# A change to a kernel

A Trainium2 kernel in raw Bass. Each change is traced through the code before it is run; then its result is given, and at the end why.

## The inputs

From the reference program:

~~~python
kernel_name = 'mk_xattn_seq_d4_seqx_r8_913f70'
~~~

The reference program's inputs, by name, type and shape:

~~~text
x: float32 [4, 512, 128]
ctx_2048: float32 [4, 77, 256]
mask_S_fk1: float32 [512]
mask_S_fk0: float32 [512]
L0_xattn_Wq: float32 [128, 1024]
L0_xattn_Wk: float32 [256, 1024]
L0_xattn_Wv: float32 [256, 1024]
L0_xattn_Wo: float32 [1024, 128]
L0_xattn_bo: float32 [128]
L0_xattn_token_indices_A: int32 [2]
L0_xattn_token_indices_B: int32 [2]
L1_xattn_wq: float32 [128, 128]
L1_xattn_wk: float32 [256, 32]
L1_xattn_wv: float32 [256, 32]
L1_xattn_wo: float32 [128, 128]
L1_xattn_norm_w: float32 [128]
L2_xattn_Wq: float32 [128, 1024]
L2_xattn_Wk: float32 [256, 1024]
L2_xattn_Wv: float32 [256, 1024]
L2_xattn_Wo: float32 [1024, 128]
L2_xattn_bo: float32 [128]
L2_xattn_token_indices_A: int32 [2]
L2_xattn_token_indices_B: int32 [2]
L3_xattn_Wq: float32 [128, 1024]
L3_xattn_Wk: float32 [256, 1024]
L3_xattn_Wv: float32 [256, 1024]
L3_xattn_Wo: float32 [1024, 128]
L3_xattn_bo: float32 [128]
L3_xattn_token_indices_A: int32 [2]
L3_xattn_token_indices_B: int32 [2]
~~~

## The kernel

This version passes the check below. Parts that the changes do not touch are left out, as marked.

~~~python
from contextlib import ExitStack
import concourse.bass as bass
from concourse import mybir
F32 = mybir.dt.float32
F32R = mybir.dt.float32r
I32 = mybir.dt.int32
ALU = mybir.AluOpType
ACT = mybir.ActivationFunctionType
AX = mybir.AxisListType
LAYERS = 4
BATCH, SEQ, C = 4, 512, 128
KEYS, CTX = 77, 256
HEADS, HDIM = 16, 64
INNER = HEADS * HDIM
P = 128
TILES = BATCH * SEQ // P
TPB = SEQ // P
HK = HEADS * KEYS
BK = BATCH * KEYS
CHUNKS = [(c * P, min(P, HK - c * P)) for c in range((HK + P - 1) // P)]
QUADS = [CHUNKS[0:4], CHUNKS[4:8], CHUNKS[8:10]]
NQ = len(QUADS)
HPB = 4
HALF = 2 * HPB
OUT_PARTS = [(0, 3), (3, 6), (6, 8), (8, 10)]
# ... lines 26 to 34 stand in the diff
def now(*steps):
    return [(step, n, 0) for step, n in steps]
def ahead(*steps):
    return [(step, n, 1) for step, n in steps]
def tile_step(s, *beside):
    steps = [("scores", s + 3)] if s + 3 < TILES else []
    steps += [("normalise", s + 1)] if 0 <= s + 1 < TILES else []
    steps += [("shift", s + 3)] if s + 3 < TILES else []
    steps += [("exp", s + 2)] if 0 <= s + 2 < TILES else []
    steps += [("residual", s // TPB - 2)] if s >= 8 and s % TPB == 0 else []
    steps += list(beside)
    steps += [("turn", s)] if s >= 0 else []
    steps += [("output", s - TPB)] if s >= TPB else []
    steps += [("split", s // TPB - 2)] if s >= 8 and s % TPB == 1 else []
    return steps
BESIDE = {-3: [("w", 0), ("v", 2), ("w", 1)], -2: [("v", 3), ("w", 2), ("v", 4)], -1: [("w", 3), ("v", 5), ("w", 4)],
          0: [("v", 6), ("w", 5)], 1: [("v", 7), ("w", 6)], 2: [("w", 7)], 3: [("vw", 0)], 4: [("vw", 1)], 5: [("vw", 2)],
# ... lines 52 to 75 stand in the diff
    ("output", 15), ("residual", 3), ("final", 3))
def build(nc, x, ctx, wq, wk, wv, wo, vectors, idx, ranks, out):
    with ExitStack() as stack:
        def sb(name, shape, dt=F32):
            return stack.enter_context(nc.sbuf_tensor(name, shape, dt))
        def lent(name, shape, dt=F32):
            with nc.sbuf_tensor(name, shape, dt) as tensor:
                return tensor
# ... lines 84 to 93 stand in the diff
        xT_lo = sb("xT_lo", [P, BATCH, SEQ], F32R)
        ones = sb("ones", [P, 1])
        halfs = sb("halfs", [P, TILES])
# ... lines 97 to 130 stand in the diff
            for n in shape:
                size *= n
            at = used[0]
            used[0] += size
            flat = pT[0:KEYS, 1].rearrange("p c n -> p (c n)")[:, at:at + size]
            if len(shape) == 1:
                return flat
            names = "abc"[:len(shape)]
            return flat.rearrange(f"p ({' '.join(names)}) -> p {' '.join(names)}", **dict(zip(names, shape)))
        side_bias = sb("side_bias", [P, 2, TPB])
        in_place = sb("in_place", [P, LAYERS, 2, MARKED])
        bias_a = sb("bias_a", [P, TPB, MARKED])
        bias = sb("bias", [P, TPB, MARKED])
# ... lines 144 to 154 left out
        marked = scratch(LAYERS)
        plain = scratch(LAYERS)
        slot = scratch(3, LAYERS)
        sides = scratch(LAYERS, 2, P)
        order = sb("order", [KEYS, LAYERS, KEYS])
        s_idx = sem("s_idx")
        s_const = sem("s_const")
        s_ctx = sem("s_ctx")
        s_x = sem("s_x")
        s_wq, s_wk, s_wv, s_wo = sem("s_wq"), sem("s_wk"), sem("s_wv"), sem("s_wo")
# ... lines 165 to 171 stand in the diff
        s_ind_mm = sem("s_ind_mm")
        s_ind = sem("s_ind")
        s_bias = sem("s_bias")
        s_biased = sem("s_biased")
        s_xT_mm, s_xT_act = sem("s_xT_mm"), sem("s_xT_act")
        s_xhi, s_xlo = sem("s_xhi"), sem("s_xlo")
# ... lines 178 to 188 stand in the diff
        s_vw_mm, s_vw = sem("s_vw_mm"), sem("s_vw")
        s_scores = sem("s_scores")
        s_max = sem("s_max")
        s_shift = sem("s_shift")
        s_exp, s_sum, s_rec, s_prob = sem("s_exp"), sem("s_sum"), sem("s_rec"), sem("s_prob")
# ... lines 194 to 204 left out
        def by_batch(bank):
            return bank[:, 0:BK].rearrange("p (b k) -> p b k", k=KEYS)
        def half_banks(h):
            return ps[:, 2 * h:2 * h + 2, 0:HPB * KEYS].rearrange("p a (h k) -> p a h k", k=KEYS)
        def columns(w, i):
            return w[i // 2][:, :, i % 2 * (INNER // 2):(i % 2 + 1) * (INNER // 2)]
        def walk(schedule, l, does):
            for step, n, later in schedule:
                if step in does:
# ... lines 214 to 226 stand in the diff
            sp.dma_start(vectors_sb[:], vectors).then_inc(s_const, 16)
# ... lines 228 to 238 stand in the diff
                sp.dma_start(out_dram[:, TPB * b:TPB * (b + 1)], x_sb[:, TPB * b:TPB * (b + 1)]).then_inc(s_stored, 16)
            sp.wait_ge(s_stored, 16 * BATCH)
        @block.tensor
        def _(pe):
            pe.wait_ge(s_idx, 32)
            pe.wait_ge(s_marked, 1)
            nc.tensor.matmul(ps[0:KEYS, 4, 0:LAYERS], before_sb, marked, start=True, stop=True)
            nc.tensor.matmul(ps[0:KEYS, 4, LAYERS:2 * LAYERS], upto_sb, marked,
                             start=True, stop=True).then_inc(s_cum_mm, 1)
            def marks(_, n):
                for l in range(LAYERS):
                    for side in range(2):
                        at = (2 * l + side) * MARKED
# ... lines 252 to 270 stand in the diff
                for kc in range(KC):
                    for b in range(BATCH):
                        mm = nc.tensor.matmul(ps[:, 2 + kc, b * KEYS:(b + 1) * KEYS], ctx_sb[:, b, kc * P:(kc + 1) * P],
                                              order[:, l], start=True, stop=True)
                    mm.then_inc(s_ctx_mm, 1)
# ... lines 276 to 281 stand in the diff
                for j in range(TPB):
                    mm = nc.tensor.transpose(ps[:, X_BANKS[b % 2], j * P:(j + 1) * P], x_sb[:, TPB * b + j], ident_sb)
                mm.then_inc(s_xT_mm, 1)
            def context_product(bank, c, hi, lo):
                passes = [(w[:, kc, c * P:(c + 1) * P], context[:, kc])
                          for kc in range(KC) for w, context in ((hi, ctx_hi), (hi, ctx_lo), (lo, ctx_hi))]
                for n, (w, context) in enumerate(passes):
# ... lines 289 to 303 stand in the diff
                if c >= 1:
                    pe.wait_ge(s_v, l * PAIRS + c)
                elif first(l):
                    pe.wait_ge(s_xT_act, BATCH)
                else:
# ... lines 309 to 323 stand in the diff
                    pe.wait_ge(s_mlo, l * HEADS + HEADS - 1)
                pe.wait_ge(s_v, l * PAIRS + (c + 1))
                for i in range(2):
                    r, h = HDIM * i, 2 * c + i
                    if h >= 2:
                        pe.wait_ge(s_w, l * HEADS + (h - 1))
                    for tile, pair in W_BEFORE.items():
                        if pair == c and tile >= 1:
                            pe.wait_ge(s_pT, l * (NQ * TILES) + (NQ * (tile - 1) + i + 1))
# ... lines 333 to 342 stand in the diff
                                          start=True, stop=True)
                mm.then_inc(s_norm_mm, 1)
            def vw_turn(l, b):
                if b == 0:
                    pe.wait_ge(s_w, l * HEADS + HEADS)
                flat = vwT[:, b].rearrange("p h k -> p (h k)")
                for q, quad in enumerate(QUADS):
                    pe.wait_ge(s_pT, l * (NQ * TILES) + (NQ * (VW_TILE + b - 1) + q + 1))
                    for i, (at, n) in enumerate(quad):
                        mm = nc.tensor.transpose(ps[0:n, TURN_BANK + q, i * P:(i + 1) * P], flat[:, at:at + n],
                                                 ident_sb)
                    mm.then_inc(s_vw_mm, 1)
            def scores(l, t):
                b, j = t // TPB, t % TPB
                if t == 0:
                    pe.wait_ge(s_mlo, l * HEADS + HEADS)
# ... lines 359 to 361 left out
                for half in range(2):
                    if t >= 1:
                        pe.wait_ge(s_shift, l * (2 * TILES) + (2 * t + half - 1))
                    for i in range(2):
                        n, h0 = 2 * half + i, HALF * half + HPB * i
                        bank = ps[:, n, 0:HPB * KEYS]
                        cols_hi = m_hi[:, b, h0:h0 + HPB].rearrange("p h k -> p (h k)")
                        cols_lo = m_lo[:, b, h0:h0 + HPB].rearrange("p h k -> p (h k)")
                        nc.tensor.matmul(bank, hi, cols_hi, start=True, stop=False)
                        nc.tensor.matmul(bank, hi, cols_lo, start=False, stop=False)
                        mm = nc.tensor.matmul(bank, lo, cols_hi, start=False, stop=True)
                    mm.then_inc(s_scores, 1)
            def turn(l, t):
                pe.wait_ge(s_prob, l * TILES + (t + 1))
                for q, quad in enumerate(QUADS):
                    n = NQ * t + q
# ... lines 378 to 391 stand in the diff
                    mm.then_inc(s_pT_mm, 1)
            def output(l, part):
                b = part // TPB
                if part % TPB == 0:
                    pe.wait_ge(s_pT, l * (NQ * TILES) + NQ * TPB * (b + 1))
                    if b == 0:
                        pe.wait_ge(s_v, l * PAIRS + PAIRS)
                    else:
                        pe.wait_ge(s_biased_out, l * BATCH + b)
                for c in range(*OUT_PARTS[part % TPB]):
                    rows = CHUNKS[c][1]
                    mm = nc.tensor.matmul(ps[:, OUT_BANK], vw[0:rows, b, c], pT[0:rows, b % 2, c],
                                          start=(c == 0), stop=(c == len(CHUNKS) - 1))
                if part % TPB == TPB - 1:
                    mm.then_inc(s_out, 1)
            def final(l, b):
                pe.wait_ge(s_resid, LAYERS * BATCH - BATCH + b + 1)
                pe.wait_ge(s_shift, LAYERS * 2 * TILES)
# ... lines 410 to 416 stand in the diff
            act.dma_start(ranks_sb, ranks).then_inc(s_idx, 16)
            act.dma_start(ctx_sb[:], ctx.rearrange("b k d -> k b d")).then_inc(s_ctx, 16)
            def turn_x(_, b):
                act.wait_ge(s_xT_mm, b + 1)
                nc.scalar.copy(xT[:, b], ps[:, X_BANKS[b % 2]]).then_inc(s_xT_act, 1)
# ... lines 422 to 437 stand in the diff
                act.wait_ge(s_resid, l * BATCH + (b + 1))
                nc.scalar.copy(xT_hi[:, b], xT[:, b]).then_inc(s_xhi, 1)
# ... lines 440 to 460 stand in the diff
                    nc.scalar.copy(vwT[:, :, h], by_batch(ps[:, TURN_BANK + h % 2])).then_inc(s_w, 1)
            def keep_vw(l, b):
                for q in range(NQ):
                    act.wait_ge(s_vw_mm, l * (NQ * BATCH) + (NQ * b + q + 1))
                    copy_quad(nc.scalar.copy, vw[:, b], q, ps[:, TURN_BANK + q]).then_inc(s_vw, 1)
            def exp(l, t):
                if t == 0:
                    act.wait_ge(s_inv, l + 1)
                act.wait_ge(s_shift, l * (2 * TILES) + 2 * (t + 1))
                nc.scalar.activation(prob[:, t % RING], prob[:, t % RING], ACT.Exp, scale=inv[:, t:t + 1]
                                     ).then_inc(s_exp, 1)
            def keep_pT(l, t):
# ... lines 473 to 475 left out
                if t == 0 and not first(l):
                    act.wait_ge(s_out, l * BATCH)
                for q in range(NQ):
                    n = NQ * t + q
                    act.wait_ge(s_pT_mm, l * (NQ * TILES) + (n + 1))
                    copy_quad(nc.scalar.copy, pT[:, b % 2, :, j * P:(j + 1) * P], q, ps[:, TURN_BANK + q]
                              ).then_inc(s_pT, 1)
            def final(l, b):
                if b % 2 == 0:
                    act.wait_ge(s_fin_mm, b + 1)
# ... lines 486 to 492 stand in the diff
            done = [0]
            def chain(ins):
# ... lines 495 to 507 left out
            nc.vector.tensor_tensor(marked, in_a, in_b, ALU.add).then_inc(s_marked, 1)
            dve.wait_ge(s_marked, 1)
            chain(nc.vector.tensor_scalar(plain, marked, -1.0, 1.0, ALU.mult, ALU.add))
            nc.vector.tensor_copy(sides[:, :, 0], in_a.unsqueeze(2).to_broadcast([KEYS, LAYERS, P]))
            nc.vector.tensor_copy(sides[:, :, 1], in_b.unsqueeze(2).to_broadcast([KEYS, LAYERS, P]))
            dve.wait_ge(s_cum_mm, 1)
            nc.vector.tensor_tensor(slot[:, 0], ps[0:KEYS, 4, 0:LAYERS], marked, ALU.mult)
            chain(nc.vector.scalar_tensor_tensor(slot[:, 1], ps[0:KEYS, 4, LAYERS:2 * LAYERS], key_sb[:, 0:1], plain,
                                                 ALU.add, ALU.mult))
            chain(nc.vector.tensor_tensor(slot[:, 2], slot[:, 0], slot[:, 1], ALU.add))
            for l in range(LAYERS):
# ... lines 519 to 525 stand in the diff
                nc.vector.tensor_copy(in_place[:].rearrange("p l s j -> p (l s j)"), ps[:, 5, 0:LAYERS * 2 * MARKED]
                                      ).then_inc(s_ind, 1)
                dve.wait_ge(s_ind, 1)
            def token_bias(l, _):
                wide = [P, TPB, MARKED]
                for side, to in ((0, bias_a), (1, bias)):
                    last = nc.vector.tensor_tensor(to[:], side_bias[:, side].unsqueeze(2).to_broadcast(wide),
                                                   in_place[:, bass.ds(l, 1), side].to_broadcast(wide), ALU.mult)
# ... lines 534 to 563 stand in the diff
                    dve.wait_ge(s_bias, l * 2 + 2)
                for half in range(2):
                    dve.wait_ge(s_scores, l * (2 * TILES) + (2 * t + half + 1))
                    places = half_banks(half)[:, :, :, 0:MARKED]
                    nc.vector.tensor_tensor(places, places, bias[:, t % TPB].unsqueeze(1).unsqueeze(1).to_broadcast(
                        [P, 2, HPB, MARKED]), ALU.add).then_inc(s_biased, 1)
            def shift(l, t):
                at = l * (2 * TILES) + 2 * t
                own_max = [mx[:, t % RING, HALF * half:HALF * (half + 1)].rearrange("p (a h) -> p a h", a=2)
                           for half in range(2)]
                for half in range(2):
                    dve.wait_ge(s_biased, at + (half + 1))
                    nc.vector.tensor_reduce(own_max[half], half_banks(half), AX.X, ALU.max).then_inc(s_max, 1)
                if t >= RING:
                    dve.wait_ge(s_pT_mm, l * (NQ * TILES) + NQ * (t - RING + 1))
                for half in range(2):
                    dve.wait_ge(s_max, at + (half + 1))
                    to = prob[:, t % RING, HALF * KEYS * half:HALF * KEYS * (half + 1)]
                    nc.vector.tensor_tensor(to.rearrange("p (a h k) -> p a h k", a=2, k=KEYS), half_banks(half),
                                            own_max[half].unsqueeze(3).to_broadcast([P, 2, HPB, KEYS]),
                                            ALU.subtract).then_inc(s_shift, 1)
            def denominators(l, t):
                dve.wait_ge(s_exp, l * TILES + (t + 1))
                nc.vector.tensor_reduce(tot[:, t % RING], by_head(prob[:, t % RING]), AX.X, ALU.add).then_inc(s_sum, 1)
            def reciprocals(l, t):
                dve.wait_ge(s_sum, l * TILES + (t + 1))
                nc.vector.reciprocal(rec[:, t % RING], tot[:, t % RING]).then_inc(s_rec, 1)
            def last_residual(l, b):
                if is_last(l) and b == BATCH - 1:
                    dve.wait_ge(s_out, l * BATCH + (b + 1))
                    dve.wait_ge(s_resid, l * BATCH + b)
                    nc.vector.scalar_tensor_tensor(xT[:, b], ps[:, OUT_BANK], bo_now[:], xT[:, b], ALU.add, ALU.add
                                                   ).then_inc(s_resid, 1)
            def final(l, b):
                if b % 2:
                    dve.wait_ge(s_fin_mm, b + 1)
# ... lines 600 to 606 stand in the diff
            nc.gpsimd.memset(ones[:], 1.0)
            nc.gpsimd.memset(halfs[:], -0.5).then_inc(s_half, 1)
            pool.wait_ge(s_half, 1)
# ... lines 610 to 618 stand in the diff
                pool.wait_ge(s_whi, l * 4 + (i + 1))
                nc.gpsimd.tensor_tensor(columns((wk_lo, wv_lo), i), columns((wk_sb, wv_sb), i),
                                        columns((wk_hi, wv_hi), i).bitcast(F32), ALU.subtract).then_inc(s_wlo, 1)
            def residual(l, b):
                if is_last(l) and b == BATCH - 1:
                    return
                pool.wait_ge(s_biased_out, l * BATCH + (b + 1))
# ... lines 626 to 637 stand in the diff
                                        rec[:, t % RING].unsqueeze(2).to_broadcast([P, HEADS, KEYS]),
                                        ALU.mult).then_inc(s_prob, 1)
            run(pool, {"split_w": split_w, "turn_x": turn_x, "normalise": normalise, "residual": residual, "split": split, "norm": norm})
def copy_quad(copy, dst, q, bank):
    full = [c for c in range(4 * q, min(4 * q + 4, len(CHUNKS))) if CHUNKS[c][1] == P]
    last = copy(dst[:, full[0]:full[-1] + 1], bank[:, 0:len(full) * P].rearrange("p (c n) -> p c n", n=P))
    for c in range(4 * q + len(full), min(4 * q + 4, len(CHUNKS))):
        rows, at = CHUNKS[c][1], (c - 4 * q) * P
        last = copy(dst[0:rows, c], bank[0:rows, at:at + P])
    return last
def lay_out(inputs):
    import numpy as np
    def heads64(w, axis):
        shape = list(w.shape)
        shape[axis:axis + 1] = [HEADS, HDIM]
        full = np.zeros(shape, w.dtype)
        small = list(w.shape)
        small[axis:axis + 1] = [HEADS, w.shape[axis] // HEADS]
        at = [slice(None)] * len(shape)
        at[axis + 1] = slice(0, w.shape[axis] // HEADS)
        full[tuple(at)] = w.reshape(small)
# ... lines 659 to 682 stand in the diff
            for name in ("L0_xattn_", None, "L2_xattn_", "L3_xattn_")]
    d["idx"] = np.broadcast_to(np.stack(rows), (KEYS, LAYERS, 4))
    masks = np.stack([a["mask_S_fk1"], a["mask_S_fk0"]]).reshape(2, TPB, P).transpose(2, 0, 1)
    d["vectors"] = np.concatenate([np.eye(P, dtype=np.float32), small.reshape(P, -1), masks.reshape(P, -1)], axis=1)
    at = np.arange(KEYS, dtype=np.float32)
    d["ranks"] = np.concatenate([np.stack([at, at - KEYS], axis=1), np.broadcast_to(at, (KEYS, KEYS)),
                                 (at[:, None] < at[None, :]), (at[:, None] >= at[None, :])], axis=1).astype(np.float32)
    return d
def kernel(**inputs):
    import numpy as np
# ... lines 693 to 704 left out
~~~

## The check

Each version is built for the chip and then run in the instruction-level simulator with its race detector on. The run must end, and the outputs must be finite and agree with the reference within bounds. A version can fail by a data race, a semaphore race, a deadlock, NaN or inf, wrong values, a read of memory that it has not written, or a refusal by the build. The simulator fills memory that was never written with NaN and refuses most reads of bytes that still belong to an earlier tile.

## Change 1, to the kernel above

~~~diff
--- before.py
+++ after.py
@@ -26,9 +26,10 @@
 KC = CTX // P
 PAIRS = INNER // P
 SUPPRESS = 20.0
+NORMED, NORM_EPS = 1, 1e-5
 RING = 4
 MARKED = 4
-NORM_W, SCALE, MEAN, EPS, BO = range(5)
+NORM_W, SCALE, BO = range(3)
 TURN_BANK, OUT_BANK, SUMS_BANK = 4, 7, 6
 M_BANK, V_BANK, X_BANKS = 2, 7, (5, 7)
 SUMS_BEFORE = {0: 10, 1: 15}
@@ -52,24 +53,27 @@
           6: [("vw", 3)]}
 W_BEFORE = {0: 5, 1: 6, 2: 7}
 VW_TILE = 3
-REST = ahead(("v", 0), ("sums", 3), ("norm", 0), ("v", 1), *[x for s in (-3, -2, -1) for x in tile_step(s, *BESIDE[s])])
-FIRST = ahead(("scale", 0), ("split_w", 0), ("turn_w", 0), ("split_w", 1), ("k", 0), ("k", 1),
+def rest(*sums):
+    return ahead(("v", 0), *sums, ("norm", 0), ("v", 1), *[x for s in (-3, -2, -1) for x in tile_step(s, *BESIDE[s])])
+FIRST = ahead(("scale", 0), ("split_w", 0), ("turn_ctx", 0), ("split_q", 0), ("split_w", 1), ("k", 0), ("k", 1),
               ("marks", 0), ("bias", 0), ("m", 0), ("k", 2), ("m", 1), ("turn_x", 0), ("k", 3), ("m", 2), ("turn_x", 1),
-              ("split_w", 2), ("sums", 0), ("k", 4), ("m", 3), ("turn_x", 2), ("split_w", 3), ("sums", 1), ("k", 5), ("m", 4),
-              ("turn_x", 3), ("sums", 2), ("k", 6), ("m", 5), ("k", 7), ("m", 6), ("m", 7)) + REST
-def sums_before_turn(steps):
-    rows = {tile: row for row, tile in SUMS_BEFORE.items()}
-    return [x for step in steps for x in (ahead(("sums", rows[step[1]])) if step[0] == "turn" and step[1] in rows else [])
-            + [step]]
-AHEAD_BESIDE = {6: [("split_w", 0)], 7: [("split_w", 1)], 10: [("split_w", 2)], 11: [("split_w", 3)]}
-LAYER = (
-    [x for s in range(13) for x in sums_before_turn(now(*tile_step(s, *BESIDE.get(s, [])))) + ahead(*AHEAD_BESIDE.get(s, []))]
-    + ahead(("scale", 0), ("bias", 0)) + now(*tile_step(13)) + ahead(("turn_w", 0))
-    + now(*tile_step(14)) + ahead(("k", 0)) + sums_before_turn(now(*tile_step(15))) + ahead(("k", 1))
-    + now(("residual", 2)) + ahead(("m", 0), ("k", 2)) + now(("output", 12)) + ahead(("m", 1), ("k", 3))
-    + now(("split", 2), ("output", 13)) + ahead(("m", 2), ("k", 4)) + now(("output", 14))
-    + ahead(("sums", 2), ("m", 3), ("k", 5)) + now(("output", 15)) + ahead(("m", 4), ("k", 6))
-    + now(("residual", 3)) + ahead(("m", 5), ("k", 7)) + now(("split", 3)) + ahead(("m", 6), ("m", 7)) + REST)
+              ("split_w", 2), ("k", 4), ("m", 3), ("turn_x", 2), ("split_w", 3), ("k", 5), ("m", 4),
+              ("turn_x", 3), ("k", 6), ("m", 5), ("k", 7), ("m", 6), ("m", 7)) + rest()
+def layer(sums_of_squares):
+    split_at = {6: 0, 7: 1, 10: 2, 11: 3}
+    row_before = {tile: row for row, tile in SUMS_BEFORE.items()} if sums_of_squares else {}
+    steps = []
+    for s in range(13):
+        steps += now(*tile_step(s, *BESIDE.get(s, []))) + (ahead(("split_w", split_at[s])) if s in split_at else [])
+    steps += ahead(("scale", 0), ("bias", 0)) + now(*tile_step(13)) + ahead(("turn_ctx", 0)) + now(*tile_step(14))
+    steps += ahead(("split_q", 0), ("k", 0)) + now(*tile_step(15)) + ahead(("k", 1)) + now(("residual", 2))
+    steps += ahead(("m", 0), ("k", 2)) + now(("output", 12)) + ahead(("m", 1), ("k", 3)) + now(("split", 2), ("output", 13))
+    steps += ahead(("m", 2), ("k", 4)) + now(("output", 14)) + ahead(*[("sums", 2)] * sums_of_squares, ("m", 3), ("k", 5))
+    steps += now(("output", 15)) + ahead(("m", 4), ("k", 6)) + now(("residual", 3)) + ahead(("m", 5), ("k", 7))
+    steps += now(("split", 3)) + ahead(("m", 6), ("m", 7)) + rest(*[("sums", 3)] * sums_of_squares)
+    return [x for step in steps
+            for x in (ahead(("sums", row_before[step[1]])) if step[0] == "turn" and step[1] in row_before else []) + [step]]
+LAYER_BEFORE_NORMED, LAYER = layer(True), layer(False)
 LAST = now(
     *[x for s in range(TILES) for x in tile_step(s, *BESIDE.get(s, [])) if x[0] != "split"],
     ("residual", 2), ("final", 0), ("final", 1), ("output", 12), ("output", 13), ("final", 2), ("output", 14),
@@ -84,10 +88,10 @@
         def sem(name):
             return stack.enter_context(nc.semaphore(name))
         ps = stack.enter_context(nc.psum_tensor("ps", [P, 8, 512], F32))
-        vectors_sb = sb("vectors_sb", [P, P + 5 * LAYERS + 2 * TPB])
+        vectors_sb = sb("vectors_sb", [P, P + 3 * LAYERS + 2 * TPB])
         ident_sb = vectors_sb[:, 0:P]
-        small_sb = vectors_sb[:, P:P + 5 * LAYERS].rearrange("p (l n) -> p l n", n=5)
-        mask_sb = vectors_sb[:, P + 5 * LAYERS:].rearrange("p (s j) -> p s j", j=TPB)
+        small_sb = vectors_sb[:, P:P + 3 * LAYERS].rearrange("p (l n) -> p l n", n=3)
+        mask_sb = vectors_sb[:, P + 3 * LAYERS:].rearrange("p (s j) -> p s j", j=TPB)
         xsq = sb("xsq", [P, SEQ])
         xT = sb("xT", [P, BATCH, SEQ])
         xT_hi = sb("xT_hi", [P, BATCH, SEQ], F32R)
@@ -97,34 +101,36 @@
         sumsq = sb("sumsq", [P, TILES])
         msum = sb("msum", [P, TILES])
         inv = sb("inv", [P, TILES])
+        scale_now = sb("scale_now", [P, 1])
         bo_now = sb("bo_now", [P, 1])
-        rowscale = sb("rowscale", [P, LAYERS])
         ctx_sb = sb("ctx_sb", [KEYS, BATCH, CTX])
         ctx_hi = sb("ctx_hi", [P, KC, BK], F32R)
         ctx_lo = sb("ctx_lo", [P, KC, BK], F32R)
-        wq_sb = sb("wq_sb", [P, INNER])
+        wq_sb = lent("wq_sb", [P, PAIRS, C])
+        wq_lo = sb("wq_lo", [P, PAIRS, C], F32R)
         wk_sb = lent("wk_sb", [P, KC, INNER])
         wk_lo = sb("wk_lo", [P, KC, INNER], F32R)
         wv_sb = lent("wv_sb", [P, KC, INNER])
         wv_lo = sb("wv_lo", [P, KC, INNER], F32R)
         wv_hi = sb("wv_hi", [P, KC, INNER], F32R)
         wo_sb = sb("wo_sb", [P, PAIRS, C])
-        wqT = wq_sb[:].rearrange("p (c n) -> p c n", n=C)
         m_hi = sb("m_hi", [P, BATCH, HEADS, KEYS], F32R)
         m_lo = sb("m_lo", [P, BATCH, HEADS, KEYS], F32R)
         vwT = lent("vwT", [P, BATCH, HEADS, KEYS])
-        kT = vwT[:, 0:2].rearrange("p b h k -> p (b h k)").rearrange("p (c n) -> p c n", n=BK)
-        sb("kT_place", [P, 2 * HK])
+        kT_hi = sb("kT_hi", [P, PAIRS, BK], F32R)
         wk_hi = sb("wk_hi", [P, KC, INNER], F32R)
         sb("vwT_end", [P, 2 * HK - KC * INNER])
         vw = sb("vw", [P, BATCH, len(CHUNKS), C])
         vT = vw[:, 0:2].rearrange("p b c n -> p (b c n)")[:, 0:PAIRS * BK].rearrange("p (c n) -> p c n", n=BK)
-        prob = sb("prob", [P, RING, HK])
-        x_sb = prob[:, 0:2].rearrange("p r n -> p (r n)")[:, 0:TILES * C].rearrange("p (t c) -> p t c", c=C)
+        prob = lent("prob", [P, RING, HK])
+        kT_lo = sb("kT_lo", [P, PAIRS, BK], F32R)
+        wq_hi = sb("wq_hi", [P, PAIRS, C], F32R)
+        sb("prob_end", [P, 2 * HK - PAIRS * C])
         mx = sb("mx", [P, RING, HEADS])
         tot = sb("tot", [P, RING, HEADS])
         rec = sb("rec", [P, RING, HEADS])
         pT = sb("pT", [P, 2, len(CHUNKS), SEQ])
+        x_sb = pT[:, 0].rearrange("p c n -> p (c n)")[:, 0:TILES * C].rearrange("p (t c) -> p t c", c=C)
         used = [0]
         def scratch(*shape):
             size = 1
@@ -165,7 +171,6 @@
         s_stored = sem("s_stored")
         s_half = sem("s_half")
         s_setup = sem("s_setup")
-        s_ready = sem("s_ready")
         s_marked = sem("s_marked")
         s_cum_mm = sem("s_cum_mm")
         s_order = sem("s_order")
@@ -178,11 +183,11 @@
         s_xsq = sem("s_xsq")
         s_norm_mm, s_sums = sem("s_norm_mm"), sem("s_sums")
         s_msum, s_inv = sem("s_msum"), sem("s_inv")
-        s_wqs = sem("s_wqs")
+        s_scale = sem("s_scale")
+        s_qhi, s_qlo = sem("s_qhi"), sem("s_qlo")
         s_whi, s_wlo = sem("s_whi"), sem("s_wlo")
-        s_wqT_mm, s_wqT_act, s_wqT_dve = sem("s_wqT_mm"), sem("s_wqT_act"), sem("s_wqT_dve")
         s_ctx_mm, s_ctx_hi, s_ctx_lo = sem("s_ctx_mm"), sem("s_ctx_hi"), sem("s_ctx_lo")
-        s_k_mm, s_k = sem("s_k_mm"), sem("s_k")
+        s_k_mm, s_khi, s_klo = sem("s_k_mm"), sem("s_khi"), sem("s_klo")
         s_v_mm, s_v = sem("s_v_mm"), sem("s_v")
         s_m_mm, s_mhi, s_mlo = sem("s_m_mm"), sem("s_mhi"), sem("s_mlo")
         s_w_mm, s_w = sem("s_w_mm"), sem("s_w")
@@ -214,13 +219,22 @@
                     does[step](l + later, n)
         def run(engine, does):
             walk(FIRST, -1, does)
-            with engine.Fori(0, LAYERS - 1) as l:
+            walk(LAYER_BEFORE_NORMED, 0, does)
+            with engine.Fori(1, LAYERS - 1) as l:
                 walk(LAYER, l, does)
             walk(LAST, LAYERS - 1, does)
         def first(l):
             return isinstance(l, int) and l == 0
         def is_last(l):
             return isinstance(l, int) and l == LAYERS - 1
+        def normed(l):
+            return isinstance(l, int) and l == NORMED
+        def pairs_each(l):
+            return 2 if normed(l) else 1
+        def has_k(l, n):
+            return l * PAIRS + pairs_each(l) * (n + 1)
+        def skips_k(l, n):
+            return n >= PAIRS // pairs_each(l)
         @block.sync
         def _(sp):
             sp.dma_start(idx_sb[:], idx).then_inc(s_idx, 16)
@@ -228,11 +242,11 @@
             for l in range(LAYERS):
                 if l >= 1:
                     sp.wait_ge(s_w_mm, l * HEADS)
-                sp.dma_start(wq_sb[:], wq[l]).then_inc(s_wq, 16)
                 sp.dma_start(wk_sb[:], wk[l].rearrange("(k p) n -> p k n", p=P)).then_inc(s_wk, 16)
-                sp.dma_start(wv_sb[:], wv[l].rearrange("(k p) n -> p k n", p=P)).then_inc(s_wv, 16)
+                sp.dma_start(wq_sb[:], wq[l].rearrange("(c p) n -> p c n", p=P)).then_inc(s_wq, 16)
                 if l == 0:
                     sp.dma_start(x_sb, x_dram).then_inc(s_x, 16)
+                sp.dma_start(wv_sb[:], wv[l].rearrange("(k p) n -> p k n", p=P)).then_inc(s_wv, 16)
                 sp.dma_start(wo_sb[:], wo[l].rearrange("(c p) n -> p c n", p=P)).then_inc(s_wo, 16)
             for b in range(BATCH):
                 sp.wait_ge(s_fin, b + 1)
@@ -252,19 +266,9 @@
                         mm = nc.tensor.matmul(ps[:, 5, at:at + MARKED], sides[:, l, side], order[:, l, 0:MARKED],
                                               start=True, stop=True)
                 mm.then_inc(s_ind_mm, 1)
-            def turn_w(l, _):
-                pe.wait_ge(s_wqs, l + 1)
+            def turn_ctx(l, _):
                 if first(l):
-                    pe.wait_ge(s_const, 16)
                     pe.wait_ge(s_order, 1)
-                else:
-                    pe.wait_ge(s_shift, l * (2 * TILES) - 1)
-                for half in range(2):
-                    for i in range(4):
-                        c = 4 * half + i
-                        mm = nc.tensor.transpose(ps[:, half, i * P:(i + 1) * P], wq_sb[:, c * P:(c + 1) * P], ident_sb)
-                    mm.then_inc(s_wqT_mm, 1)
-                if first(l):
                     pe.wait_ge(s_ctx, 16)
                 else:
                     pe.wait_ge(s_shift, l * (2 * TILES))
@@ -276,6 +280,7 @@
             def turn_x(_, b):
                 if b == 0:
                     pe.wait_ge(s_x, 16)
+                    pe.wait_ge(s_const, 16)
                     pe.wait_ge(s_ind, 1)
                 if b >= 2:
                     pe.wait_ge(s_xT_act, b - 1)
@@ -289,15 +294,15 @@
                     mm = nc.tensor.matmul(bank, w, context, start=(n == 0), stop=(n == len(passes) - 1))
                 return mm
             def k(l, c):
+                if skips_k(l, c):
+                    return
                 if c % 4 == 0:
                     pe.wait_ge(s_wlo, l * 4 + (c // 4 + 1))
                 if c == 0:
                     pe.wait_ge(s_ctx_lo, l + 1)
-                    pe.wait_ge(s_wqT_act, l + 1)
-                    pe.wait_ge(s_wqT_dve, l + 1)
                 if c >= 2:
-                    pe.wait_ge(s_k, l * PAIRS + (c - 1))
-                context_product(ps[:, c % 2, 0:BK], c, wk_hi, wk_lo).then_inc(s_k_mm, 1)
+                    pe.wait_ge(s_klo, has_k(l, c - 2))
+                context_product(ps[:, c % 2, 0:BK], c, wk_hi, wk_lo).then_inc(s_k_mm, pairs_each(l))
             def v(l, c):
                 if c % 4 == 0:
                     pe.wait_ge(s_wlo, l * 4 + (c // 4 + 3))
@@ -309,15 +314,20 @@
                     pe.wait_ge(s_biased_out, l * BATCH)
                 context_product(ps[:, V_BANK, 0:BK], c, wv_hi, wv_lo).then_inc(s_v_mm, 1)
             def m(l, c):
-                pe.wait_ge(s_k, l * PAIRS + (c + 1))
+                n = c // pairs_each(l)
+                pe.wait_ge(s_klo, has_k(l, n))
+                if c == 0:
+                    pe.wait_ge(s_qlo, l + 1)
                 for h in (2 * c, 2 * c + 1):
-                    r = HDIM * (h % 2)
+                    rows = slice(HDIM * (h % 2), HDIM * (h % 2) + HDIM)
                     if h >= 3:
                         pe.wait_ge(s_mlo, l * HEADS + (h - 2))
                     if h == 2 and not first(l):
                         pe.wait_ge(s_pT, l * (NQ * TILES))
-                    nc.tensor.matmul(ps[:, M_BANK + h % 3, 0:BK], wqT[r:r + HDIM, c], kT[r:r + HDIM, c],
-                                     start=True, stop=True).then_inc(s_m_mm, 1)
+                    bank = ps[:, M_BANK + h % 3, 0:BK]
+                    nc.tensor.matmul(bank, wq_hi[rows, c], kT_hi[rows, n], start=True, stop=False)
+                    nc.tensor.matmul(bank, wq_hi[rows, c], kT_lo[rows, n], start=False, stop=False)
+                    nc.tensor.matmul(bank, wq_lo[rows, c], kT_hi[rows, n], start=False, stop=True).then_inc(s_m_mm, 1)
             def w(l, c):
                 if c == 0:
                     pe.wait_ge(s_wo, (l + 1) * 16)
@@ -333,10 +343,10 @@
                     nc.tensor.matmul(ps[:, TURN_BANK + i, 0:BK], wo_sb[r:r + HDIM, c], vT[r:r + HDIM, c],
                                      start=True, stop=True).then_inc(s_w_mm, 1)
             def sums(l, b):
-                pe.wait_ge(s_xsq, l * BATCH + (b + 1))
-                if b == 3 or first(l) and b:
-                    pe.wait_ge(s_sums, l * BATCH + b)
-                elif not first(l):
+                pe.wait_ge(s_xsq, b + 1)
+                if b == 3:
+                    pe.wait_ge(s_sums, b)
+                else:
                     pe.wait_ge(s_pT, (l - 1) * (NQ * TILES) + NQ * SUMS_BEFORE.get(b, TILES))
                 for j in range(TPB):
                     mm = nc.tensor.matmul(ps[:, SUMS_BANK, j:j + 1], xsq[:, j * P:(j + 1) * P], ones[:],
@@ -378,14 +388,14 @@
                     if t in W_BEFORE and q < 2:
                         pe.wait_ge(s_w, l * HEADS + (2 * W_BEFORE[t] + q + 1))
                     elif t == 0:
-                        pe.wait_ge(s_sums, l * BATCH + BATCH)
+                        pe.wait_ge(s_exp, l * TILES + 1)
                     elif VW_TILE <= t < VW_TILE + BATCH:
                         pe.wait_ge(s_vw, l * (NQ * BATCH) + (n + 1 - NQ * VW_TILE))
                     else:
                         pe.wait_ge(s_pT, l * (NQ * TILES) + (n - 2))
                     for row, before in SUMS_BEFORE.items():
-                        if t == before and TURN_BANK + q == SUMS_BANK and not is_last(l):
-                            pe.wait_ge(s_sums, (l + 1) * BATCH + (row + 1))
+                        if t == before and TURN_BANK + q == SUMS_BANK and first(l):
+                            pe.wait_ge(s_sums, row + 1)
                     for i, (at, rows) in enumerate(quad):
                         mm = nc.tensor.transpose(ps[0:rows, TURN_BANK + q, i * P:(i + 1) * P],
                                                  prob[:, t % RING, at:at + rows], ident_sb)
@@ -410,7 +420,7 @@
                 for j in range(TPB):
                     mm = nc.tensor.transpose(ps[:, b, j * P:(j + 1) * P], xT[:, b, j * P:(j + 1) * P], ident_sb)
                 mm.then_inc(s_fin_mm, 1)
-            run(pe, {"marks": marks, "turn_x": turn_x, "turn_w": turn_w, "k": k, "v": v, "m": m, "w": w, "sums": sums, "vw": vw_turn,
+            run(pe, {"marks": marks, "turn_x": turn_x, "turn_ctx": turn_ctx, "k": k, "v": v, "m": m, "w": w, "sums": sums, "vw": vw_turn,
                      "scores": scores, "turn": turn, "output": output, "final": final})
         @block.scalar
         def _(act):
@@ -422,16 +432,16 @@
                 act.wait_ge(s_xT_act, b + 1)
                 nc.scalar.copy(xT_hi[:, b], xT[:, b]).then_inc(s_xhi, 1)
             def keep_sums(l, b):
-                act.wait_ge(s_norm_mm, l * BATCH + (b + 1))
+                act.wait_ge(s_norm_mm, b + 1)
                 nc.scalar.copy(sumsq[:, TPB * b:TPB * (b + 1)], ps[:, SUMS_BANK, 0:TPB]).then_inc(s_sums, 1)
             def biased_output(l, b):
                 if is_last(l) and b == BATCH - 1:
                     return
                 act.wait_ge(s_bo, l + 1)
-                if b >= 1 and is_last(l):
+                if first(l) and b >= 1:
+                    act.wait_ge(s_norm_mm, b)
+                elif not first(l):
                     act.wait_ge(s_resid, l * BATCH + b)
-                elif b >= 1:
-                    act.wait_ge(s_norm_mm, (l + 1) * BATCH + b)
                 act.wait_ge(s_out, l * BATCH + (b + 1))
                 nc.scalar.activation(xsq[:], ps[:, OUT_BANK], ACT.Identity, bias=bo_now[:]).then_inc(s_biased_out, 1)
             def split(l, b):
@@ -440,21 +450,27 @@
             def split_w(l, i):
                 act.wait_ge(s_wk if i < 2 else s_wv, (l + 1) * 16)
                 nc.scalar.copy(columns((wk_hi, wv_hi), i), columns((wk_sb, wv_sb), i)).then_inc(s_whi, 1)
-            def turn_w(l, _):
-                act.wait_ge(s_wqT_mm, l * 2 + 1)
-                nc.scalar.copy(wqT[:, 0:4].rearrange("p c n -> p (c n)"), ps[:, 0]).then_inc(s_wqT_act, 1)
+            def split_q(l, _):
+                act.wait_ge(s_wq, (l + 1) * 16)
+                nc.scalar.copy(wq_hi[:], wq_sb[:]).then_inc(s_qhi, 1)
+            def turn_ctx(l, _):
                 act.wait_ge(s_ctx_mm, l * 2 + 2)
                 nc.scalar.copy(ctx_hi[:], ps[:, 2:4, 0:BK]).then_inc(s_ctx_hi, 1)
             def k(l, c):
-                act.wait_ge(s_k_mm, l * PAIRS + (c + 1))
-                nc.scalar.copy(kT[:, c], ps[:, c % 2, 0:BK]).then_inc(s_k, 1)
+                if skips_k(l, c):
+                    return
+                act.wait_ge(s_k_mm, has_k(l, c))
+                nc.scalar.copy(kT_hi[:, c], ps[:, c % 2, 0:BK]).then_inc(s_khi, pairs_each(l))
             def v(l, c):
                 act.wait_ge(s_v_mm, l * PAIRS + (c + 1))
                 nc.scalar.copy(vT[:, c], ps[:, V_BANK, 0:BK]).then_inc(s_v, 1)
             def m(l, c):
+                if c == 0:
+                    act.wait_ge(s_scale, l + 1)
                 for h in (2 * c, 2 * c + 1):
                     act.wait_ge(s_m_mm, l * HEADS + (h + 1))
-                    nc.scalar.copy(m_hi[:, :, h], by_batch(ps[:, M_BANK + h % 3])).then_inc(s_mhi, 1)
+                    nc.scalar.activation(m_hi[:, :, h], by_batch(ps[:, M_BANK + h % 3]), ACT.Copy, scale=scale_now[:]
+                                         ).then_inc(s_mhi, 1)
             def w(l, c):
                 for h in (2 * c, 2 * c + 1):
                     act.wait_ge(s_w_mm, l * HEADS + (h + 1))
@@ -486,7 +502,7 @@
                     if b:
                         act.wait_ge(s_fin, b)
                     nc.scalar.copy(x_sb[:, TPB * b:TPB * (b + 1)].rearrange("p t c -> p (t c)"), ps[:, b]).then_inc(s_fin, 1)
-            run(act, {"sums": keep_sums, "split_w": split_w, "turn_x": turn_x, "turn_w": turn_w, "k": k, "v": v, "m": m, "w": w, "vw": keep_vw, "exp": exp,
+            run(act, {"split_q": split_q, "sums": keep_sums, "split_w": split_w, "turn_x": turn_x, "turn_ctx": turn_ctx, "k": k, "v": v, "m": m, "w": w, "vw": keep_vw, "exp": exp,
                       "turn": keep_pT, "residual": biased_output, "split": split, "final": final})
         @block.vector
         def _(dve):
@@ -519,7 +535,6 @@
                 last = nc.vector.tensor_scalar(order[:, l], keys_sb, slot[:, 2, l:l + 1], None, ALU.is_equal)
             last.then_inc(s_order, 1)
             dve.wait_ge(s_const, 16)
-            nc.vector.tensor_tensor(rowscale[:], small_sb[:, :, NORM_W], small_sb[:, :, SCALE], ALU.mult).then_inc(s_ready, 1)
             chain(nc.vector.tensor_scalar(side_bias[:], mask_sb, 1.0, SUPPRESS, ALU.subtract, ALU.mult))
             def marks(_, n):
                 dve.wait_ge(s_ind_mm, 1)
@@ -534,30 +549,35 @@
                 last.then_inc(s_bias, 1)
                 dve.wait_ge(s_bias, l * 2 + 1)
                 nc.vector.tensor_tensor(bias[:], bias[:], bias_a[:], ALU.add).then_inc(s_bias, 1)
-            def scale_wq(l, _):
-                dve.wait_ge(s_wq, (l + 1) * 16)
-                if first(l):
-                    dve.wait_ge(s_ready, 1)
-                nc.vector.tensor_scalar(wq_sb[:], wq_sb[:], rowscale[:, bass.ds(l, 1)], None, ALU.mult).then_inc(s_wqs, 1)
+            def scale(l, _):
+                nc.vector.tensor_tensor(scale_now[:], small_sb[:, bass.ds(l, 1), NORM_W], small_sb[:, bass.ds(l, 1), SCALE],
+                                        ALU.mult).then_inc(s_scale, 1)
             def split_w(l, i):
                 if first(l):
                     dve.wait_ge(s_whi, i + 1)
                     nc.vector.tensor_tensor(columns((wk_lo, wv_lo), i), columns((wk_sb, wv_sb), i),
                                             columns((wk_hi, wv_hi), i).bitcast(F32), ALU.subtract).then_inc(s_wlo, 1)
-            def turn_w(l, _):
-                dve.wait_ge(s_wqT_mm, l * 2 + 2)
-                nc.vector.tensor_copy(wqT[:, 4:8].rearrange("p c n -> p (c n)"), ps[:, 1]).then_inc(s_wqT_dve, 1)
+            def turn_ctx(l, _):
                 dve.wait_ge(s_ctx_hi, l + 1)
                 nc.vector.tensor_tensor(ctx_lo[:], ps[:, 2:4, 0:BK], ctx_hi[:].bitcast(F32), ALU.subtract).then_inc(s_ctx_lo, 1)
+            def split_q(l, _):
+                dve.wait_ge(s_qhi, l + 1)
+                nc.vector.tensor_tensor(wq_lo[:], wq_sb[:], wq_hi[:].bitcast(F32), ALU.subtract).then_inc(s_qlo, 1)
+            def k(l, c):
+                if skips_k(l, c):
+                    return
+                dve.wait_ge(s_khi, has_k(l, c))
+                nc.vector.tensor_tensor(kT_lo[:, c], ps[:, c % 2, 0:BK], kT_hi[:, c].bitcast(F32), ALU.subtract
+                                        ).then_inc(s_klo, pairs_each(l))
             def m(l, c):
                 for h in (2 * c, 2 * c + 1):
                     dve.wait_ge(s_mhi, l * HEADS + (h + 1))
-                    nc.vector.tensor_tensor(m_lo[:, :, h], by_batch(ps[:, M_BANK + h % 3]), m_hi[:, :, h].bitcast(F32),
-                                            ALU.subtract).then_inc(s_mlo, 1)
+                    nc.vector.scalar_tensor_tensor(m_lo[:, :, h], by_batch(ps[:, M_BANK + h % 3]), scale_now[:],
+                                                   m_hi[:, :, h].bitcast(F32), ALU.mult, ALU.subtract).then_inc(s_mlo, 1)
             def norm(l, _):
-                dve.wait_ge(s_sums, l * BATCH + BATCH)
-                nc.vector.tensor_scalar(msum[:], sumsq[:], small_sb[:, bass.ds(l, 1), MEAN],
-                                        small_sb[:, bass.ds(l, 1), EPS], ALU.mult, ALU.add).then_inc(s_msum, 1)
+                if normed(l):
+                    dve.wait_ge(s_sums, BATCH)
+                    nc.vector.tensor_scalar(msum[:], sumsq[:], 1.0 / C, NORM_EPS, ALU.mult, ALU.add).then_inc(s_msum, 1)
                 nc.vector.tensor_copy(bo_now[:], small_sb[:, bass.ds(l, 1), BO]).then_inc(s_bo, 1)
             def add_bias(l, t):
                 if t == 0:
@@ -600,7 +620,7 @@
                     dve.wait_ge(s_fin, b)
                     nc.vector.tensor_copy(x_sb[:, TPB * b:TPB * (b + 1)].rearrange("p t c -> p (t c)"), ps[:, b]
                                           ).then_inc(s_fin, 1)
-            run(dve, {"split_w": split_w, "residual": last_residual, "marks": marks, "bias": token_bias, "scale": scale_wq, "turn_w": turn_w, "m": m, "norm": norm, "scores": add_bias,
+            run(dve, {"split_w": split_w, "residual": last_residual, "marks": marks, "bias": token_bias, "scale": scale, "split_q": split_q, "k": k, "turn_ctx": turn_ctx, "m": m, "norm": norm, "scores": add_bias,
                       "shift": shift, "exp": denominators, "normalise": reciprocals, "final": final})
         @block.gpsimd
         def _(pool):
@@ -610,9 +630,6 @@
             def turn_x(_, b):
                 pool.wait_ge(s_xhi, b + 1)
                 nc.gpsimd.tensor_tensor(xT_lo[:, b], xT[:, b], xT_hi[:, b].bitcast(F32), ALU.subtract).then_inc(s_xlo, 1)
-                if b >= 1:
-                    pool.wait_ge(s_norm_mm, b)
-                nc.gpsimd.tensor_tensor(xsq[:], xT[:, b], xT[:, b], ALU.mult).then_inc(s_xsq, 1)
             def split_w(l, i):
                 if first(l):
                     return
@@ -626,12 +643,16 @@
                 nc.gpsimd.tensor_tensor(xT[:, b], xT[:, b], xsq[:], ALU.add).then_inc(s_resid, 1)
             def split(l, b):
                 pool.wait_ge(s_resid, l * BATCH + (b + 1))
-                nc.gpsimd.tensor_tensor(xsq[:], xT[:, b], xT[:, b], ALU.mult).then_inc(s_xsq, 1)
+                if first(l):
+                    nc.gpsimd.tensor_tensor(xsq[:], xT[:, b], xT[:, b], ALU.mult).then_inc(s_xsq, 1)
                 pool.wait_ge(s_xhi, (l + 1) * BATCH + (b + 1))
                 nc.gpsimd.tensor_tensor(xT_lo[:, b], xT[:, b], xT_hi[:, b].bitcast(F32), ALU.subtract).then_inc(s_xlo, 1)
             def norm(l, _):
-                pool.wait_ge(s_msum, l + 1)
-                nc.gpsimd.tensor_tensor(inv[:], msum[:], halfs[:], ALU.pow).then_inc(s_inv, 1)
+                if normed(l):
+                    pool.wait_ge(s_msum, 1)
+                    nc.gpsimd.tensor_tensor(inv[:], msum[:], halfs[:], ALU.pow).then_inc(s_inv, 1)
+                else:
+                    nc.gpsimd.memset(inv[:], 1.0).then_inc(s_inv, 1)
             def normalise(l, t):
                 pool.wait_ge(s_rec, l * TILES + (t + 1))
                 nc.gpsimd.tensor_tensor(by_head(prob[:, t % RING]), by_head(prob[:, t % RING]),
@@ -659,24 +680,25 @@
         shape = list(w.shape)
         shape[axis] = INNER
         return full.reshape(shape)
-    def repeated(w):
-        kv = 4
-        d = w.shape[1] // kv
-        return np.repeat(w.reshape(w.shape[0], kv, d), HEADS // kv, axis=1).reshape(w.shape[0], HEADS * d)
+    def repeated(w, times):
+        d = w.shape[1] // 4
+        full = np.zeros((w.shape[0], HEADS, d), w.dtype)
+        full[:, 0:4 * times] = np.repeat(w.reshape(w.shape[0], 4, d), times, axis=1)
+        return full.reshape(w.shape[0], HEADS * d)
     big = ("L0_xattn_", "L2_xattn_", "L3_xattn_")
     a = {k: np.asarray(v) for k, v in inputs.items()}
     def stack(name, one):
         return np.stack([a[big[0] + name], one, a[big[1] + name], a[big[2] + name]])
     d = {"x": a["x"], "ctx": a["ctx_2048"]}
-    d["wq"] = stack("Wq", heads64(a["L1_xattn_wq"], 1))
-    d["wk"] = stack("Wk", heads64(repeated(a["L1_xattn_wk"]), 1))
-    d["wv"] = stack("Wv", heads64(repeated(a["L1_xattn_wv"]), 1))
+    d["wq"] = stack("Wq", heads64(a["L1_xattn_wq"], 1)).transpose(0, 2, 1)
+    d["wk"] = stack("Wk", heads64(repeated(a["L1_xattn_wk"], 2), 1))
+    d["wv"] = stack("Wv", heads64(repeated(a["L1_xattn_wv"], 4), 1))
     d["wo"] = stack("Wo", heads64(a["L1_xattn_wo"], 0))
     zeros, ones = np.zeros((C,), np.float32), np.ones((C,), np.float32)
-    plain, normed = (HDIM ** -0.5, 0.0, 1.0), (8 ** -0.5, 1.0 / C, 1e-5)
-    small = np.zeros((P, LAYERS, 5), np.float32)
+    small = np.zeros((P, LAYERS, 3), np.float32)
     small[:, :, NORM_W] = np.stack([ones, a["L1_xattn_norm_w"], ones, ones], axis=1)
-    small[:, :, SCALE:EPS + 1] = np.array([plain, normed, plain, plain], np.float32)
+    small[:, :, SCALE] = HDIM ** -0.5
+    small[:, NORMED, SCALE] = (C // HEADS) ** -0.5
     small[:, :, BO] = stack("bo", zeros).T
     none = np.full((2,), -1000, np.int32)
     rows = [np.concatenate([a[name + "token_indices_A"], a[name + "token_indices_B"]] if name else [none, none])
~~~

### Trace

1. Hunks in order.
   - Constants: `NORMED`, `NORM_EPS`; small columns cut from 5 to 3.
   - Schedule: `rest`, `FIRST`, `layer(True/False)`; sums only ahead of layer 1; `turn_w` becomes `turn_ctx` plus `split_q`.
   - SBUF: `vectors_sb` shrinks; `scale_now` new, `rowscale` gone; `wq_sb` lent under `wq_lo`; `kT_hi` in vwT's place; `kT_lo` and `wq_hi` in prob's place; `x_sb` in `pT[:, 0]`.
   - Semaphores: `s_ready`, `s_wqs`, `s_wqT_*`, `s_k` removed; `s_scale`, `s_qhi`, `s_qlo`, `s_khi`, `s_klo` added.
   - `run`: layer 0 walked with int 0, Fori from 1; helpers `has_k`, `skips_k`.
   - SP: wq read as `(c p) n`, DMA order changed.
   - PE: `turn_ctx`, `turn_x`, `k`, `m`, `sums`, `turn`.
   - ACT: sums, biased output, `split_q`, `k`, scaled `m`.
   - DVE: `scale`, `split_q`, `k`, `m`, `norm`.
   - Pool: no squares in `turn_x`, square only in layer 0, `norm` memset.
   - `lay_out`: transposed wq, `repeated(w, times)`.

2. Overlay sizes in floats per partition. prob is 4·1232 = 4928. kT_lo is 8·308 = 2464, exactly slots 0 and 1; wq_hi is 1024, inside slot 2; prob_end is 2464−1024 = 1440. The sum is 4928. vwT: kT_hi 2464, wk_hi 2048, vwT_end 416, sum 4928. x_sb takes 2048 of the 5120 in `pT[:, 0]`, while scratch sits in `pT[:, 1]`. Growth is negligible; space closes.

3. Does wq_hi trample prob slot 2 (tile 14)? ACT runs `split_q` after `tile_step(14)`, whose `keep_pT(14)` waited on `s_pT_mm` up to l·48+45, so PE has read all of slot 2. Pool's normalise(14) came before that through `s_prob`. Next writer: DVE `shift(l+1, 2)`. DVE has first run `m(7)`, which waits `s_mhi` at head 16, hence all `s_m_mm`. Closed both ways.

4. kT_lo over slots 0 and 1 (tiles 12, 13): DVE `k` waits `s_khi`, ACT waits `s_k_mm`, and PE issues k(0) after turn(14). The Trainium skill's tensor-engine page states matmuls complete in program order, so turns 12 and 13 have finished. DVE `shift(l+1, 0)` follows all of its `m` steps. Closed.

5. kT_hi in vwT: ACT first writes it after `keep_vw(3)` (step 6), which waited for the transposes. It is overwritten by `w`, and PE's `w` waits `s_mlo` at l·16+15, with DVE's `k` reads earlier in DVE's order. The last m products precede w in PE order. Closed.

6. wq_sb and wq_lo share bytes. DMA for layer l waits `s_w_mm` ≥ 16l; w follows every m of layer l−1 on PE, and m waited `s_qlo`. `split_q` subtracts elementwise at equal addresses after `s_qhi`, the form wk uses. All operands are SBUF at partition 0, so no quadrant mismatch. Closed.

7. x_sb: DMA fills it, PE `turn_x` waits `s_x` and now `s_const`, the identity's first use, since `turn_ctx` only multiplies by `order`. The first `keep_pT(0,0)` follows those transposes. At the end, ACT `final(0)` waits `s_fin_mm`; PE issued it after output(11), the last reader of `pT[:, 0]`. Batch 3 is in `pT[:, 1]`. Closed.

8. PSUM banks 0 and 1: the wait `s_shift` ≥ 32l−1 went with `turn_w`. `turn_ctx` waits `s_shift` ≥ 32l, stronger, and precedes k. k(c≥2) waits `s_klo` at `has_k(l, c−2)`, and DVE subtracts only after ACT's copy, so both readers are done and never share the bank at once. Banks 2 and 3: k(0) waits `s_ctx_lo` before m(0). Bank 4: h=2 waits `s_pT` ≥ 48l; in layer 0, `s_order` covers DVE's reads of the counts. Each m group opens and closes with three matmuls, and reuse waits `s_mlo` ≥ h−2. Closed.

9. Normed layer counts: `k` runs for n = 0..3, each adding 2, so the semaphores go from 8 to 10, 12, 14, 16. m(0), m(1) wait for 10; m(2), m(3) for 12; m(7) for 16. k(2) waits `s_klo` ≥ 10. Layer 2 starts at 17, matching 16+1. Is an increment of 2 by a compute engine legal? The skill overview says compute semaphores increment by 1, while `then_inc` takes a value. The Trainium skill does not say that 2 is refused; this remains a residual doubt. The wait on `s_wlo` ≥ l·4+2 lost with k(4) is covered by v(0)'s l·4+3.

10. Int 0 for layer 0: does `first(0)` being true in now-steps drop a needed wait? `keep_pT` would only wait for 0. `turn` takes the `s_sums` wait. `biased_output` waits `s_norm_mm` ≥ b for b ≥ 1. Nothing lost.

11. Sums in layer 0: sums(0) before turn 10 waits `s_xsq` 1 (Pool split(0) at s=9) and `s_pT` 30. Turn 10, q=2, waits `s_sums` 1. sums(1) before turn 15 waits `s_xsq` 2 (s=13) and `s_pT` 45. sums(2) waits `s_pT` 48; sums(3) waits `s_sums` 3. ACT residual 1 at s=12 needs `s_norm_mm` 1, already issued at turn 10; residual 3 needs 3, and sums(2) precedes output(15). No cycle. xsq is rewritten only after each reader: layer 1's b=0 write follows ACT's own `keep_sums(3)`, which waited 4, and later layers wait `s_resid`.

12. Turn 0, q=2 now waits `s_exp` ≥ 16l+1. ACT's exp follows both `keep_sums(3)` and the previous layer's last bank-6 copy, and the skill calls ACT's queue strict FIFO. Closed.

13. bo_now: `norm` lost its `s_sums` wait outside layer 1. Can DVE overwrite it while ACT's biased_output(l−1, 3) reads? DVE ran m(7) first, needing `s_mhi` from ACT steps placed after residual(3). Closed. scale_now likewise: DVE rewrites after m(l−1, 7); ACT waits `s_scale`, and DVE's own read follows through `s_mhi`. Layer 0's read of small_sb follows `dve.wait_ge(s_const, 16)`.

14. inv: Pool memsets 1.0 after normalise(l−1, 15), which came after exp(15) through sum and rec. Layer 1 uses `s_msum` 1 and `s_sums` 4. `s_inv` rises once per layer. Closed.

15. End-of-layer order: DVE split_q and k(0) wait on ACT, which waits on PE's turn 14; PE k(0) needs only `s_wlo` and `s_ctx_lo`, already queued. PE m(0) needs `s_klo` and `s_qlo`. In `FIRST`, DVE's marks follow k(1), as on PE. No cycle.

16. Values: m's output partition is x's feature, where `NORM_W·SCALE` belongs. ACT writes round(scale·m), DVE writes scale·m minus that. `repeated(wk, 2)` puts kv n twice in pair n, and heads 2c, 2c+1 use kv c//2. wq transposed gives rows `(c p)` = inner. inv is 1 elsewhere, as 0·sum+1 was. Operand legality: one PSUM input, scalar [P,1] in SBUF. An ACTIVATE takes a pointer scale. The DRAM declarations (693-704) are left out, so the wq shape there is not judged.

17. No fault is established. Riskiest is the prob overlay: kT_lo is closed by `dve.wait_ge(s_khi, has_k(l, c))` behind `s_k_mm`, and wq_hi by `keep_pT(14)`. The remaining doubts are the increment of 2 and the scaled Copy at the builder. The forecast is a pass.

Verdict before the run: it passes the check (chance of passing: 83 in 100).

### Result

The version passed the check.

## Why change 1 passed

A near version failed with a data race:

~~~text
PsumBankConflict: PSUM bank conflict (core 0): Activation READ(ps) and the earlier PE WRITE(ps) both use PSUM bank 7, partitions 0-31, and nothing orders them: the earlier instruction is PE instruction #807 and engine Activation is only synchronized with PE instructions through #792.
Prior Instruction I-1171 :  PE Matmult out=[dt.float32@ps_set+3584:[[4096, 128], [1, 308]]] in=[dt.float32r@ctx_hi_set:[[616, 128], [1, 308]], dt.float32r@wv_lo_set+768:[[2048, 128], [1, 128]]] start_tensor_calc=False stop_tensor_calc=False tile_size=(128, 128) tile_position=(0, 0) 
[cut]
~~~

From that version to this one (the hunks that bear on the fault; 6 others are left out):

~~~diff
--- before.py
+++ after.py
@@ -232,12 +232,8 @@
         def pairs_each(l):
             return 2 if normed(l) else 1
-        def has_pair(l, c):
-            return l * PAIRS + pairs_each(l) * (c // pairs_each(l) + 1)
-        def has_product(l, c):
-            return l * PAIRS + pairs_each(l) * (c + 1)
-        def product_of(l, c):
-            return c // pairs_each(l)
-        def skips(l, c):
-            return c >= PAIRS // pairs_each(l)
+        def has_k(l, n):
+            return l * PAIRS + pairs_each(l) * (n + 1)
+        def skips_k(l, n):
+            return n >= PAIRS // pairs_each(l)
         @block.sync
         def _(sp):
@@ -306,24 +302,23 @@
                     pe.wait_ge(s_ctx_lo, l + 1)
                 if c >= 2:
-                    pe.wait_ge(s_klo, has_product(l, c - 2))
+                    pe.wait_ge(s_klo, has_k(l, c - 2))
                 context_product(ps[:, c % 2, 0:BK], c, wk_hi, wk_lo).then_inc(s_k_mm, pairs_each(l))
             def v(l, c):
-                if skips(l, c):
-                    return
                 if c % 4 == 0:
                     pe.wait_ge(s_wlo, l * 4 + (c // 4 + 3))
                 if c >= 1:
-                    pe.wait_ge(s_v, has_product(l, c - 1))
+                    pe.wait_ge(s_v, l * PAIRS + c)
                 elif first(l):
                     pe.wait_ge(s_xT_act, BATCH)
                 else:
                     pe.wait_ge(s_biased_out, l * BATCH)
-                context_product(ps[:, V_BANK, 0:BK], c, wv_hi, wv_lo).then_inc(s_v_mm, pairs_each(l))
+                context_product(ps[:, V_BANK, 0:BK], c, wv_hi, wv_lo).then_inc(s_v_mm, 1)
             def m(l, c):
-                pe.wait_ge(s_klo, has_pair(l, c))
+                n = c // pairs_each(l)
+                pe.wait_ge(s_klo, has_k(l, n))
                 if c == 0:
                     pe.wait_ge(s_qlo, l + 1)
                 for h in (2 * c, 2 * c + 1):
-                    rows, n = slice(HDIM * (h % 2), HDIM * (h % 2) + HDIM), product_of(l, c)
+                    rows = slice(HDIM * (h % 2), HDIM * (h % 2) + HDIM)
                     if h >= 3:
                         pe.wait_ge(s_mlo, l * HEADS + (h - 2))
@@ -463,13 +458,11 @@
                 nc.scalar.copy(ctx_hi[:], ps[:, 2:4, 0:BK]).then_inc(s_ctx_hi, 1)
             def k(l, c):
-                if skips(l, c):
+                if skips_k(l, c):
                     return
-                act.wait_ge(s_k_mm, has_product(l, c))
+                act.wait_ge(s_k_mm, has_k(l, c))
                 nc.scalar.copy(kT_hi[:, c], ps[:, c % 2, 0:BK]).then_inc(s_khi, pairs_each(l))
             def v(l, c):
-                if skips(l, c):
-                    return
-                act.wait_ge(s_v_mm, has_product(l, c))
-                nc.scalar.copy(vT[:, c], ps[:, V_BANK, 0:BK]).then_inc(s_v, pairs_each(l))
+                act.wait_ge(s_v_mm, l * PAIRS + (c + 1))
+                nc.scalar.copy(vT[:, c], ps[:, V_BANK, 0:BK]).then_inc(s_v, 1)
             def m(l, c):
                 if c == 0:
~~~

The easiest place to break is the pairing count for the normed layer. `normed(l)` holds only when `isinstance(l, int)`. Layer 1's products start as ahead-steps of `walk(LAYER_BEFORE_NORMED, 0, does)`, where l is the int 1. Its now-steps run inside `engine.Fori(1, LAYERS - 1)`, where `normed(l)` is false. All eight k steps and all eight m steps lie in the ahead part, so `has_k` and `skips_k` see int 1 throughout: four increments of 2 take the semaphores from 8 to 16.

The v steps straddle the boundary: 0 to 5 are ahead, 6 and 7 are in the loop. The near version paired v too. Its v(0) to v(3) brought `s_v_mm` and `s_v` to 16, and v(4) and v(5) were skipped. In the loop v(6) was not skipped. PE's wait for 14 and ACT's wait for 15 were both already met, so ACT's copy was not ordered after the product.

The message fits: `wv_lo_set+768` is 6·128, and `ps_set+3584` is bank 7. The reader is named only as Activation; likely it is the v(6) copy. The passing version keeps `act.wait_ge(s_v_mm, l * PAIRS + (c + 1))` with increments of 1, so v(6) needs 15 and gets exactly 15. The unordered access rule comes from the message; the counts come from the code.

The trace in hindsight. The forecast was right. Step 9 came nearest to deciding it: its counts for k and m (8 to 16 by twos, layer 2 starting at 17) recount correctly. It never asked whether every k and m step of layer 1 sees an int l, and step 10 asked about int 0 only for layer 0. The boundary at `Fori(1, LAYERS - 1)`, where the near version broke, was therefore left unexamined, and the overlay named riskiest in step 17 is not what that run tested. The result settles two doubts for the build and simulator: a compute increment of 2 and `ACT.Copy` with a pointer scale. It does not settle them for a chip. Step 16 left the DRAM declarations unjudged because they are left out.

To carry over. When a helper changes semaphore increments or skips steps only for an int layer index, list which steps of that layer run ahead with the int and which run inside the Fori. A semaphore whose steps straddle the two needs counts that agree on both sides.
